# Earlier expert-output gather gated by a count of used tiles, and a re-spaced combine/projection/output tail shared by all engines

A Trainium2 kernel in raw Bass, reviewed for correctness before it was run.

## The reference

~~~python
import numpy as np
import jax
import jax.numpy as jnp
def _softmax(x, axis=-1):
    return jax.nn.softmax(x, axis=axis)
def _gelu(x):
    return jax.nn.gelu(x, approximate=True)
def _silu(x):
    return jax.nn.silu(x)
def _sigmoid(x):
    return jax.nn.sigmoid(x)
def _layernorm(x, axis=-1, eps=1e-05):
    m = jnp.mean(x, axis=axis, keepdims=True)
    v = jnp.var(x, axis=axis, keepdims=True)
    return (x - m) / jnp.sqrt(v + eps)
def _scatter_add(tgt, idx, src, axis=0):
    return tgt.at[idx].add(src)
def _segment_sum(src, seg, n):
    return jax.ops.segment_sum(src, seg, n)
kernel_name = 'mk_prb_d1_jaxref_r8_5eaeaf'
def setup_inputs(seed: int=0):
    np.random.seed(seed)
    _w = jnp.asarray
    def _L0_attn_setup():
        import jax, jax.numpy as jnp
        import numpy as np
        B, L, D_MODEL = (2, 128, 256)
        D_INNER, D_STATE, D_CONV, DT_RANK = (512, 16, 4, 128)
        def _scan_op(c1, c2):
            a1, b1 = c1
            a2, b2 = c2
            return (a1 * a2, a2 * b1 + b2)
        key = jax.random.key(seed)
        ks = jax.random.split(key, 12)
        s_in = 1.0 / np.sqrt(D_MODEL)
        s_xp = 1.0 / np.sqrt(D_INNER)
        hidden_states = jax.random.normal(ks[0], (B, L, D_MODEL), dtype=jnp.float32)
        in_proj_w = jax.random.uniform(ks[1], (2 * D_INNER, D_MODEL), minval=-s_in, maxval=s_in)
        conv_w = jax.random.uniform(ks[2], (D_INNER, D_CONV), minval=-0.5, maxval=0.5)
        conv_b = jax.random.uniform(ks[3], (D_INNER,), minval=-0.5, maxval=0.5)
        x_proj_w = jax.random.uniform(ks[4], (DT_RANK + 2 * D_STATE, D_INNER), minval=-s_xp, maxval=s_xp)
        dt_std = DT_RANK ** (-0.5)
        dt_proj_w = jax.random.uniform(ks[5], (D_INNER, DT_RANK), minval=-dt_std, maxval=dt_std)
        dt = jnp.exp(jax.random.uniform(ks[6], (D_INNER,)) * (np.log(0.1) - np.log(0.001)) + np.log(0.001))
        dt = jnp.clip(dt, 0.0001)
        dt_proj_b = dt + jnp.log(-jnp.expm1(-dt))
        A_log = jnp.log(jnp.tile(jnp.arange(1, D_STATE + 1, dtype=jnp.float32), (D_INNER, 1)))
        D = jnp.ones((D_INNER,), dtype=jnp.float32)
        out_proj_w = jax.random.uniform(ks[7], (D_MODEL, D_INNER), minval=-s_xp, maxval=s_xp)
        return {'hidden_states': hidden_states, 'in_proj_w': in_proj_w, 'conv_w': conv_w, 'conv_b': conv_b, 'x_proj_w': x_proj_w, 'dt_proj_w': dt_proj_w, 'dt_proj_b': dt_proj_b, 'A_log': A_log, 'D': D, 'out_proj_w': out_proj_w}
    _L0_attn_in = _L0_attn_setup()
    def _L0_ffn_setup():
        import jax, jax.numpy as jnp
        import numpy as np
        NUM_EXPERTS = 64
        TOP_K = 8
        HIDDEN = 256
        INTER = 128
        key = jax.random.key(seed)
        k1, k2, k3, k4 = jax.random.split(key, 4)
        scale = 1.0 / np.sqrt(HIDDEN)
        hidden_states = jax.random.normal(k1, (4, 256, HIDDEN), dtype=jnp.float32)
        gate_w = jax.random.normal(k2, (NUM_EXPERTS, HIDDEN), dtype=jnp.float32) * scale
        w13 = jax.random.normal(k3, (NUM_EXPERTS, 2 * INTER, HIDDEN), dtype=jnp.float32) * scale
        w2 = jax.random.normal(k4, (NUM_EXPERTS, HIDDEN, INTER), dtype=jnp.float32) * (1.0 / np.sqrt(INTER))
        return {'hidden_states': hidden_states, 'gate_w': gate_w, 'w13': w13, 'w2': w2}
    _L0_ffn_in = _L0_ffn_setup()
    _d = {'L0_attn_hidden_states': _L0_attn_in['hidden_states'], 'L0_attn_in_proj_w': _L0_attn_in['in_proj_w'], 'L0_attn_conv_w': _L0_attn_in['conv_w'], 'L0_attn_conv_b': _L0_attn_in['conv_b'], 'L0_attn_x_proj_w': _L0_attn_in['x_proj_w'], 'L0_attn_dt_proj_w': _L0_attn_in['dt_proj_w'], 'L0_attn_dt_proj_b': _L0_attn_in['dt_proj_b'], 'L0_attn_A_log': _L0_attn_in['A_log'], 'L0_attn_D': _L0_attn_in['D'], 'L0_attn_out_proj_w': _L0_attn_in['out_proj_w'], 'L0_ffn_gate_w': _L0_ffn_in['gate_w'], 'L0_ffn_w13': _L0_ffn_in['w13'], 'L0_ffn_w2': _L0_ffn_in['w2']}
    _x0 = _d['L0_attn_hidden_states']
    _d['L0_attn_hidden_states'] = jax.random.normal(jax.random.fold_in(jax.random.key(seed), 1), (2, 512, 256), dtype=_x0.dtype)
    del _x0
    return _d
def reference(L0_attn_hidden_states, L0_attn_in_proj_w, L0_attn_conv_w, L0_attn_conv_b, L0_attn_x_proj_w, L0_attn_dt_proj_w, L0_attn_dt_proj_b, L0_attn_A_log, L0_attn_D, L0_attn_out_proj_w, L0_ffn_gate_w, L0_ffn_w13, L0_ffn_w2):
    def _L0_attn_ref(hidden_states, in_proj_w, conv_w, conv_b, x_proj_w, dt_proj_w, dt_proj_b, A_log, D, out_proj_w):
        import jax, jax.numpy as jnp
        import numpy as np
        B, L, D_MODEL = (2, 128, 256)
        D_INNER, D_STATE, D_CONV, DT_RANK = (512, 16, 4, 128)
        def _scan_op(c1, c2):
            a1, b1 = c1
            a2, b2 = c2
            return (a1 * a2, a2 * b1 + b2)
        d_inner = conv_w.shape[0]
        d_conv = conv_w.shape[1]
        d_state = A_log.shape[1]
        dt_rank = dt_proj_w.shape[1]
        xz = jnp.einsum('bld,ed->ble', hidden_states, in_proj_w)
        x, z = jnp.split(xz, 2, axis=-1)
        x_t = x.transpose(0, 2, 1)
        kern = conv_w[:, None, :]
        x_c = jax.lax.conv_general_dilated(x_t, kern, window_strides=(1,), padding=[(d_conv - 1, 0)], feature_group_count=d_inner)
        x = (x_c + conv_b[None, :, None]).transpose(0, 2, 1)
        x = jax.nn.silu(x)
        x_dbl = jnp.einsum('bld,ed->ble', x, x_proj_w)
        dt = x_dbl[..., :dt_rank]
        Bm = x_dbl[..., dt_rank:dt_rank + d_state]
        Cm = x_dbl[..., dt_rank + d_state:]
        dt = jnp.einsum('blr,dr->bld', dt, dt_proj_w) + dt_proj_b
        dt = jax.nn.softplus(dt + dt_proj_b)
        A = -jnp.exp(A_log)
        deltaA = jnp.exp(dt[..., None] * A)
        deltaB_u = dt[..., None] * Bm[:, :, None, :] * x[..., None]
        _, states = jax.lax.associative_scan(_scan_op, (deltaA, deltaB_u), axis=1)
        y = jnp.sum(states * Cm[:, :, None, :], axis=-1) + x * D
        y = y * z
        return jnp.einsum('bld,ed->ble', y, out_proj_w)
    def _L0_ffn_ref(hidden_states, gate_w, w13, w2):
        import jax, jax.numpy as jnp
        import numpy as np
        NUM_EXPERTS = 64
        TOP_K = 8
        HIDDEN = 256
        INTER = 128
        orig_shape = hidden_states.shape
        x = hidden_states.reshape(-1, HIDDEN)
        logits = jnp.einsum('th,eh->te', x, gate_w)
        probs = jax.nn.softmax(logits, axis=-1)
        topk_w, topk_idx = jax.lax.top_k(probs, TOP_K)
        combine = (jax.nn.one_hot(topk_idx, NUM_EXPERTS, dtype=x.dtype) * topk_w[..., None]).sum(axis=1)
        def step(acc, inp):
            w13_e, w2_e, c = inp
            g = x @ w13_e[:INTER].T
            u = x @ w13_e[INTER:].T
            h = jax.nn.silu(g) * u
            o = h @ w2_e.T
            return (acc + c[:, None] * o, None)
        out0 = jnp.zeros_like(x)
        out, _ = jax.lax.scan(step, out0, (w13, w2, combine.T))
        return out.reshape(orig_shape)
    x = L0_attn_hidden_states
    xn = _layernorm(x, axis=-1)
    x = x + _L0_attn_ref(xn, L0_attn_in_proj_w, L0_attn_conv_w, L0_attn_conv_b, L0_attn_x_proj_w, L0_attn_dt_proj_w, L0_attn_dt_proj_b, L0_attn_A_log, L0_attn_D, L0_attn_out_proj_w) + _L0_ffn_ref(xn, L0_ffn_gate_w, L0_ffn_w13, L0_ffn_w2)
    return x
_drawn_inputs = setup_inputs
def setup_inputs(seed=0):
    import zlib
    import numpy as np
    out = dict(_drawn_inputs(seed))
    spreads = {'L0_attn_D': (1.0, 0.6)}
    factors = {'L0_attn_x_proj_w': 8.0,
     'L0_attn_dt_proj_w': 8.0,
     'L0_attn_dt_proj_b': 8.0,
     'L0_attn_A_log': 8.0}
    for name, (base, spread) in spreads.items():
        noise = np.random.default_rng([zlib.crc32(name.encode()), seed]).standard_normal(out[name].shape)
        drawn = base * np.exp(spread * noise) if base else spread * noise
        out[name] = jnp.asarray(drawn.astype(out[name].dtype))
    for name, factor in factors.items():
        out[name] = (out[name] * factor).astype(out[name].dtype)
    return out
~~~

## The kernel before

This version passed the check below.

Parts that the change does not touch are left out, as marked.

~~~python
from contextlib import ExitStack
import concourse.bass as bass
from concourse import mybir
F32 = mybir.dt.float32
BF16 = mybir.dt.bfloat16
I32 = mybir.dt.int32
U32 = mybir.dt.uint32
ALU = mybir.AluOpType
ACT = mybir.ActivationFunctionType
AX = mybir.AxisListType
P = 128
B, L, DM = 2, 512, 256
DI, NS, DC, R = 512, 16, 4, 128
E, K, INTER = 64, 8, 128
T = B * L
NT = T // P
KD = DM // P
DT = DI // P
G = B * DT
UNITS = G * NS
TILES = T * K // P + E
WGU = KD * 2 * INTER
WCOL = WGU + DM
PAIRS = TILES // 2
LAG = 4
EPS = 1e-5
C = 2
CW, CB, DTB, DSKIP, ALOG, NPAR = 0, DC, DC + 1, DC + 2, DC + 3, DC + 3 + NS
assert UNITS == P and TILES == 128 and NT == G and L == 512 and DM == 2 * P and 2 * INTER == DM
def program(nc, x, w_in, par, w_x, w_dt, w_out, w_gate, w_moe, out, bc_dram, slot_x, slot_y):
    with ExitStack() as ctx:
        def sb(name, shape, dt=F32):
            return ctx.enter_context(nc.sbuf_tensor(name, shape, dt))
        def sem(name):
            return ctx.enter_context(nc.semaphore(name))
# ... lines 36 to 73 left out
        m8 = sb("m8", [P, NT, K])
        k8 = sb("k8", [P, NT, K])
        c8 = sb("c8", [P, NT, K])
        slot = sb("slot", [P, NT * K], U32)
        slot_r = sb("slot_r", [P, NT * K], U32)
        half = sb("half", [P, 2, NT * K], U32)
        place = sb("place", [P, 2, NT * K], U32)
        n_tile = sb("n_tile", [E, 1])
        n_junk = sb("n_junk", [E, 8])
        base = sb("base", [E, 1])
        upto = sb("upto", [E, 1])
        tile_e = sb("tile_e", [1, TILES], I32)
        pair_e = sb("pair_e", [1, PAIRS], I32)
        xg = sb("xg", [P, 2, 2, DM])
        th = sb("th", [P, 2 * INTER])
        gt = sb("gt", [P, 2 * INTER])
        hp = sb("hp", [P, L])
        PS = [ctx.enter_context(nc.psum_tensor(f"bank{i}", [P, 512], F32)) for i in range(8)]
        xT = xw[:, 0].rearrange("p (k t) -> p k t", k=KD)
        win = xw[:, 1].rearrange("p (k e) -> p k e", k=KD)
        zeros = bc[:, 0:2].rearrange("p a b l -> p (a b l)")
        wflat = wring[0:E].rearrange("p a b -> p (a b)")
        cum, cmp = wflat[:, 0:T], wflat[:, T:T + TILES]
        bcs = dbu
        dtr = hc
# ... lines 99 to 105 left out
        ysb = x_sb[:, 4:8].rearrange("p (a b) d -> p a b d", a=2)
        hps = [hp[:], mask[:].rearrange("p t e -> p (t e)")]
        w_all = wring[:].rearrange("p a b -> p (a b)")
        diag = w_all[:, 0:2 * K * P].rearrange("p (k q) -> p k q", k=2 * K)
        whole = [w_all[:, i * L:(i + 1) * L] for i in range(6)]
        sp_e = [dA[:, 0], dA[:, 1]] + whole
        hc_first = whole + [wdt[:], xg[:, 0].rearrange("p j d -> p (j d)"), xg[:, 1].rearrange("p j d -> p (j d)"),
                            wx[:].rearrange("p t n -> p (t n)")[:, 0:L]] + [
            f[:].rearrange("p t e -> p (t e)") for f in (mask, prob, key)] + [hp[:], hc[:, 0], hc[:, 1]]
        hc_end = [hc[:, 0], hc[:, 1], xg[:, 0].rearrange("p j d -> p (j d)"), xg[:, 1].rearrange("p j d -> p (j d)")] + [
            f[:].rearrange("p t e -> p (t e)") for f in (prob, mask, key)] + [whole[4]]
        u_g = u[:].rearrange("p b d l -> p (b d) l")
        rows = [xw[:, 0].rearrange("p (k d) -> p k d", k=K),
                xw[:, 1].rearrange("p (k d) -> p k d", k=K),
                dt_sb[:, 0:DT].rearrange("p g l -> p (g l)").rearrange("p (k d) -> p k d", k=K),
                dtu[:, 0:DT].rearrange("p g l -> p (g l)").rearrange("p (k d) -> p k d", k=K)]
        room = xw[:].rearrange("p a b -> p (a b)")
        w_buf = [room[:, i * WCOL:(i + 1) * WCOL] for i in range(4)] + [wring[:, i] for i in range(4)]
        x_buf = [xg[:].rearrange("p a j d -> p (a j) d"), room[:, 4 * WCOL:4 * WCOL + 4 * DM].rearrange("p (j d) -> p j d", j=4)]
        Y_ACC, ROW, H, XT, GU, YT = PS[0], [PS[1], PS[2]], PS[3], PS[4], [PS[5], PS[6]], PS[7]
        def dA_light(n):
            return ROW[n % 2][:] if n % NS else dA[:, 0]
        OUT = [PS[i][:, 0:DM] for i in (4, 5, 6, 7, 1, 2, 4, 5)]
        ld_x, ld_x1, ld_gate, ld_in, ld_par, ld_wx, ld_wdt, ld_wout = map(
            sem, "ld_x ld_x1 ld_gate ld_in ld_par ld_wx ld_wdt ld_wout".split())
        consts, zset = sem("consts"), sem("zset")
        zeroed = sem("zeroed")
        ln, sd_ready = sem("ln"), sem("sd_ready")
        xt_ps, xt_ready = sem("xt_ps"), sem("xt_ready")
        pe_r, rt, ac_r = sem("pe_r"), sem("rt"), sem("ac_r")
        paired, ids = sem("paired"), sem("ids")
        in_ps, in_ready, in_tap = sem("in_ps"), sem("in_ready"), sem("in_tap")
        conv = [sem(f"conv{d}") for d in range(DT)]
        u_ready = sem("u_ready")
        bc_ps, bc_row, bc_st = map(sem, "bc_ps bc_row bc_st".split())
        bc_ld = [sem(f"bc_ld{q}") for q in range(NS // 4)]
        split, picked = sem("split"), sem("picked")
        row_ps = [sem("row_ps0"), sem("row_ps1")]
        row_ok = [sem("row_ok0"), sem("row_ok1")]
        dr_ps, dr_ready = sem("dr_ps"), sem("dr_ready")
        dt_ps, dt_abs, dt_max = sem("dt_ps"), sem("dt_abs"), sem("dt_max")
        sp_x, sp_s, sp_c, sp_ln, sp_v, a_exp, small = map(sem, "sp_x sp_s sp_c sp_ln sp_v a_exp small".split())
        scat, ld_res = sem("scat"), sem("ld_res")
# ... lines 149 to 164 left out
        CONSTS = 6
        RT_SUB, RT_PROB, RT_MAX, RT_REP, RT_MASK = 2, 5, 5 + NT, 5 + 2 * NT, 6 + 2 * NT
        RT_CUM0, RT_CUM, RT_NT, RT_BASE, RT_UPTO, RT_POS, RT_CMP, RT_KEY = range(RT_MASK + 1, RT_MASK + 9)
        RT_K8 = RT_KEY + NT
        RT_SLOT, RT_SLOT1, RT_TILE = RT_K8 + 1, RT_K8 + 2, RT_K8 + 3
        SP_STEPS = 3
        G1, GH, G2, G3 = 1, DT - 1, G - 2, G - 1
        QG = NS // 2
        RING, PART = 8, 4
        LIGHT = 3 * QG // 2
        V_HEAVY, V_LAST = (GH - G1) * LIGHT, (GH - G1) * LIGHT + 2 * QG
        assert V_LAST + (G2 - GH - 1) * LIGHT == PAIRS
        ZERO_DMAS = 16
        Z_BANK = [PS[i] for i in (0, 1, 2, 3, 1, 2, 4, 5)]
        PROJ = {9: (4, 0), 11: (4, 1), 13: (5, 0), 15: (5, 1), 17: (6, 0), 19: (6, 1), 21: (7, 0), 23: (7, 1),
                25: (6, 2), 27: (7, 2), 29: (4, 2), 30: (5, 2)}
        block = ctx.enter_context(nc.Block())
        def at(t, i):
            return t[:, bass.ds(i, 1)].rearrange("p a l -> p (a l)")
        @block.sync
        def _(sp):
            sp.dma_start(x_sb[:, 0:NT // 2], x_t[:, 0:NT // 2]).then_inc(ld_x, 16)
            sp.dma_start(x_sb[:, NT // 2:NT], x_t[:, NT // 2:NT]).then_inc(ld_x1, 16)
            sp.dma_start(wgate[:], w_gate.rearrange("(k p) e -> p k e", p=P)).then_inc(ld_gate, 16)
            sp.dma_start(win, w_in.rearrange("(k p) e -> p k e", p=P)).then_inc(ld_in, 16)
            sp.dma_start(pars[:], par.rearrange("(t p) n -> p t n", p=P)).then_inc(ld_par, 16)
# ... lines 191 to 203 left out
            for q in range(NS // 4):
                for c in range(2):
                    sp.dma_start(bc[:, 4 * q:4 * q + 4, c], bc_v[c, 4 * q:4 * q + 4].partition_broadcast(P)).then_inc(bc_ld[q], 16)
            sp.wait_ge(ids, 1)
            for j in range(2):
                sp.sem_inc(y_st[j], 16)
# ... lines 210 to 217 left out
            def store_y(o, j):
                sp.dma_start(slot_y_t[bass.ds(o, 1), j].rearrange("a p j d -> p (a j) d"), ysb[:, j]).then_inc(y_st[j], 16)
            sp.wait_ge(z_ps, G)
            for i in range(2):
                load_w(i, i)
            sp.wait_ge(scat, 16 * NT * K)
            sp.wait_ge(acc_ok, 3 * PART + C)
            for i in range(2):
                load_x(i, i)
            def steps(O, last=False):
                for i in range(4):
                    p = 4 * O + i
                    if not last and i % 2:
                        sp.wait_ge(t_ok, p + 1)
                        load_x(2 * O + i // 2 + 2, i // 2)
                    if not last or i < 2:
                        sp.wait_ge(ye_ok, p + 1 + C)
                        load_w(p + 2, (i + 2) % 4)
                    sp.wait_ge(yc_ok, p + 1 + C)
                    store_y(2 * O + i // 2, i % 2)
            with sp.Fori(0, PAIRS // 4 - 1) as O:
                steps(O)
            steps(PAIRS // 4 - 1, last=True)
            for j in range(2):
                sp.wait_ge(yc_ok, PAIRS + j + 1 + C)
                store_y(PAIRS // 2, j)
            sp.wait_ge(gu_ok, PAIRS + 1 + C)
            for j in range(2):
                sp.wait_ge(y_st[j], 16 * (PAIRS // 2 + 1) + 16)
            sp.dma_start(x_sb[:], x_t).then_inc(ld_res, 16)
            for t in range(NT):
                if t < NT - 1:
                    sp.wait_ge(cb_out, t + 1)
                else:
                    sp.wait_ge(fin, K + 1)
                sp.dma_start(out_t[:, t], x_sb[:, t]).then_inc(o_st, 16)
            sp.wait_ge(o_st, 16 * NT)
        @block.gpsimd
        def _(pool):
            nc.gpsimd.memset(zeros, 0.0).then_inc(zset, 1)
            nc.gpsimd.memset(ones[:], 1.0).then_inc(consts, 1)
            nc.gpsimd.memset(xpad[:, :, :, 0:DC - 1], 0.0).then_inc(consts, 1)
            nc.gpsimd.iota(thr[:], [[P, 8]], base=0, channel_multiplier=0,
                           allow_small_or_imprecise_dtypes=True).then_inc(consts, 1)
            nc.gpsimd.iota(tau[:], [[1, TILES]], base=0, channel_multiplier=0,
                           allow_small_or_imprecise_dtypes=True).then_inc(consts, 1)
            pool.wait_ge(consts, 4)
            nc.gpsimd.affine_select(out=ident[:], in_=ones[:], compare_op=ALU.is_equal, fill=0.0, base=0,
                                    pattern=[[-1, P]], channel_multiplier=1).then_inc(consts, 1)
            nc.gpsimd.affine_select(out=tri[:], in_=ones[0:E, 0:E], compare_op=ALU.is_gt, fill=0.0, base=0,
                                    pattern=[[1, E]], channel_multiplier=-1).then_inc(consts, 1)
            pool.wait_ge(consts, CONSTS)
            pool.wait_ge(rt, RT_SLOT)
            pool.wait_ge(zeroed, 16 * ZERO_DMAS)
            for t in range(NT):
                for k in range(K):
                    pool.indirect_dma_start(
                        slot_x, bass.IndirectOffsetOnAxis(ap=slot[:, t * K + k:t * K + k + 1], axis=0),
                        x_sb[:, t, :], None).then_inc(scat, 16)
            def spread_u(g, n, j):
                pool.wait_ge(scan_ok, g * NS + n + C - 1)
                pool.sem_inc(tick, 1)
                nc.gpsimd.tensor_tensor(dbu[:, j], at(dtu, g), bc[:, bass.ds(n, 1), 0].rearrange(
                    "p a l -> p (a l)"), ALU.mult).then_inc(dbu_ok, 1)
            def add_pair(r, j):
                pool.wait_ge(hc_ok, G1 * NS + 2 * r + 2 + C)
                pool.wait_ge(acc_ok, G1 * NS + 2 * r - 2 + C)
                nc.gpsimd.tensor_tensor(hps[j], hc[:, 0], hc[:, 1], ALU.add).then_inc(hp_ok, 1)
            def pairs(g, q):
                for i in range(2):
                    for j in range(2):
                        spread_u(g, 4 * q + 2 * i + j, j)
                    add_pair((g - G1) * QG + 2 * q + i - 1, 1 - i)
            with pool.Fori(G1, DT) as g:
                with pool.Fori(0, QG // 2) as q:
                    pairs(g, q)
            pool.wait_ge(row_ok[0], NS + 1)
            with pool.Fori(DT, G2) as g:
                with pool.Fori(0, QG // 2) as q:
                    pairs(g, q)
            add_pair((G2 - G1) * QG - 1, 1)
            for j in range(2):
                pool.wait_ge(y_st[j], 16 * (PAIRS // 2 + 1) + 16)
            pool.wait_ge(z_ps, G)
            pool.wait_ge(dA_ok, DT * NS)
            pool.wait_ge(dbu_ok, (DT - 1) * NS)
            pool.wait_ge(dbv_ok, NS)
            for t in range(NT):
                if t >= 4:
                    pool.wait_ge(cb_ok, K * (t - 2))
                for k in range(K):
                    pool.indirect_dma_start(
                        rows[t % 4][:, k, :], None, slot_y,
                        bass.IndirectOffsetOnAxis(ap=slot_r[:, t * K + k:t * K + k + 1], axis=0)).then_inc(g_ld[t % 4], 16)
        @block.vector
        def _(dve):
            def conv_block(d):
                dve.wait_ge(in_ready, 2 * d + 2)
                dve.wait_ge(in_tap, 2 * d + 2)
                for j in range(DC - 1):
                    if j:
                        dve.wait_ge(conv[d], j)
                    nc.vector.scalar_tensor_tensor(u[:, :, d], xpad[:, :, d, j:j + L], pars[:, d, CW + j:CW + j + 1],
                                                   u[:, :, d], ALU.mult, ALU.add).then_inc(conv[d], 1)
            for t in range(NT):
                if t % (NT // 2) == 0:
                    dve.wait_ge([ld_x, ld_x1][t // (NT // 2)], 16)
                nc.vector.bn_stats(stats[:, t], x_sb[:, t]).then_inc(ln, 1)
            dve.wait_ge(ln, NT)
            for t in range(NT):
                nc.vector.bn_aggr(mv[:, t], stats[:, t]).then_inc(ln, 1)
            dve.wait_ge(ln, 2 * NT)
            nc.vector.tensor_scalar(ve[:], mv[:, :, 1], EPS, None, ALU.add).then_inc(ln, 1)
            dve.wait_ge(sd_ready, 1)
            nc.vector.reciprocal(rstd[:], sd[:]).then_inc(ln, 1)
            dve.wait_ge(ln, 2 * NT + 2)
            for t in range(NT):
                nc.vector.tensor_scalar(x_sb[:, t], x_sb[:, t], mv[:, t, 0:1], rstd[:, t:t + 1],
                                        ALU.subtract, ALU.mult).then_inc(ln, 1)
            for h in range(2):
                dve.wait_ge(xt_ps, 2 * h + 1)
# ... lines 339 to 344 left out
            dve.wait_ge(ac_r, 1)
            nc.vector.tensor_reduce(sm[:], prob[:], AX.X, ALU.add).then_inc(rt, 1)
            dve.wait_ge(rt, 3)
            nc.vector.reciprocal(rs[:], sm[:]).then_inc(rt, 1)
            dve.wait_ge(rt, 4)
            nc.vector.tensor_tensor(prob[:], prob[:], rs[:].unsqueeze(2).broadcast_to([P, NT, E]), ALU.mult).then_inc(rt, 1)
            dve.wait_ge(rt, RT_PROB)
            for t in range(NT):
# ... lines 353 to 356 left out
            dve.wait_ge(rt, RT_REP)
            nc.vector.tensor_scalar(mask[:], mask[:], 0.0, None, ALU.is_lt).then_inc(rt, 1)
            dve.wait_ge(ld_par, 16)
            dve.wait_ge(consts, CONSTS)
# ... lines 361 to 363 left out
            zrow = zeros[0:E, 0:512]
            nc.vector.tensor_tensor_scan(cum[:, 0:512], zrow, PS[5][0:E, :], 0.0, ALU.add, ALU.add).then_inc(rt, 1)
            dve.wait_ge(rt, RT_CUM0)
            nc.vector.tensor_tensor_scan(cum[:, 512:1024], zrow, PS[6][0:E, :], cum[:, 511:512], ALU.add, ALU.add).then_inc(rt, 1)
            dve.wait_ge(rt, RT_CUM)
            nc.vector.tensor_scalar(n_junk[:], thr[:], cum[:, T - 1:T], None, ALU.is_lt, ALU.add,
                                    accum_out=n_tile[:]).then_inc(rt, 1)
            dve.wait_ge(pe_r, 3)
            nc.vector.tensor_scalar(base[:], PS[4][0:E, 0:1], float(P), None, ALU.mult).then_inc(rt, 1)
            dve.wait_ge(rt, RT_NT)
            nc.vector.tensor_tensor(upto[:], PS[4][0:E, 0:1], n_tile[:], ALU.add).then_inc(rt, 1)
            dve.wait_ge(rt, RT_BASE)
            nc.vector.tensor_scalar(cum, cum, base[:], None, ALU.add).then_inc(rt, 1)
            dve.wait_ge(rt, RT_UPTO)
            nc.vector.tensor_scalar(cmp, tau[:], upto[:], None, ALU.is_ge).then_inc(rt, 1)
            dve.wait_ge(pe_r, 4)
            nc.vector.tensor_tensor(key[:].rearrange("p t e -> p (t e)"), mask[:].rearrange("p t e -> p (t e)"),
                                    PS[7][:], ALU.mult).then_inc(rt, 1)
            dve.wait_ge(rt, RT_KEY)
            for t in range(NT):
# ... lines 384 to 387 left out
            for i, first in enumerate((-1.0, float(LAG * P - 1))):
                nc.vector.tensor_scalar(both[i], k8f, first, None, ALU.add).then_inc(paired, 1)
            for i in range(2):
                dve.wait_ge(paired, 2 if i == 0 else 4)
                nc.vector.tensor_scalar(half[:, i], both[i], 7, 3, ALU.logical_shift_right, ALU.bitwise_and).then_inc(paired, 1)
                nc.vector.tensor_scalar(place[:, i], both[i], P - 1, 2, ALU.bitwise_and, ALU.logical_shift_left).then_inc(paired, 1)
            for i in range(2):
                dve.wait_ge(paired, 6 + i)
                nc.vector.tensor_scalar(both[i], both[i], 9, 9, ALU.logical_shift_right, ALU.logical_shift_left).then_inc(paired, 1)
            for i in range(2):
                dve.wait_ge(paired, 8 + i)
                nc.vector.tensor_tensor(half[:, i], half[:, i], place[:, i], ALU.bitwise_or).then_inc(paired, 1)
            for i in range(2):
                dve.wait_ge(paired, 9 + i)
                nc.vector.tensor_tensor(both[i], both[i], half[:, i], ALU.bitwise_or).then_inc(rt, 1)
            dve.wait_ge(pe_r, 5)
            nc.vector.tensor_scalar(tile_e[:], PS[4][0:1, P:P + TILES], float(E - 1), None, ALU.min).then_inc(rt, 1)
            of_pair = tile_e[:].rearrange("a (p j) -> a p j", j=2)
            dve.wait_ge(rt, RT_TILE)
            nc.vector.scalar_tensor_tensor(pair_e[:], of_pair[:, :, 1], float(E), of_pair[:, :, 0], ALU.mult, ALU.add).then_inc(ids, 1)
            for d in range(1, DT):
                conv_block(d)
            nc.vector.tensor_tensor(pick[:], ident[0:3 * 2 * NS, 0:2 * NS], ident[0:3 * 2 * NS, 2 * NS:2 * 2 * NS], ALU.add).then_inc(picked, 1)
            def pick_key(t):
                nc.vector.tensor_tensor(picks, key[:, t:t + 2].unsqueeze(2).broadcast_to([P, 2, K, E]),
                                        k8[:, t:t + 2].unsqueeze(3).broadcast_to([P, 2, K, E]), ALU.is_equal).then_inc(c8_eq, 1)
            def pick_prob(t):
                dve.wait_ge(c8_eq, t // 2 + 1)
                nc.vector.tensor_tensor(picks, picks, prob[:, t:t + 2].unsqueeze(2).broadcast_to([P, 2, K, E]),
                                        ALU.mult).then_inc(c8_pr, 1)
            def weigh(t):
                dve.wait_ge(c8_pr, t // 2 + 1)
                nc.vector.tensor_reduce(c8[:, t:t + 2], picks, AX.X, ALU.add).then_inc(c8_ok, 1)
            for t in (0, 2, 4):
                if t:
# ... lines 423 to 427 left out
            for b in range(B):
                nc.vector.tensor_scalar(a_neg[:, b * DT:(b + 1) * DT], a_pos[:], -1.0, None, ALU.mult).then_inc(small, 1)
                nc.vector.tensor_copy(d_col[:, b * DT:(b + 1) * DT], pars[:, :, DSKIP:DSKIP + 1]).then_inc(small, 1)
            nc.vector.tensor_scalar(dtb2[:], pars[:, :, DTB:DTB + 1], 2.0, None, ALU.mult).then_inc(small, 1)
            dve.wait_ge(small, 5)
            dve.wait_ge(picked, 1)
            nc.vector.tensor_tensor(pick[:], pick[:], ident[0:3 * 2 * NS, 2 * 2 * NS:3 * 2 * NS], ALU.add).then_inc(picked, 1)
            dve.wait_ge(split, 1)
            nc.vector.tensor_tensor(rest[0:3 * 2 * NS], PS[3][0:3 * 2 * NS, :], parts[:], ALU.subtract).then_inc(split, 1)
# ... lines 437 to 442 left out
            def over_zero(g):
                dve.wait_ge(dt_abs, g + 1)
                nc.vector.tensor_scalar(dt_sb[:, g], PS[4 + g % 4][:], dtb2[:, g % DT], 0.0, ALU.add, ALU.max).then_inc(dt_max, 1)
            def plus_one(g):
                dve.wait_ge(sp_x, g + 1)
                nc.vector.tensor_scalar(sp_l[:, g], sp_e[g], 1.0, None, ALU.add).then_inc(sp_s, 1)
            def rounded(g):
                dve.wait_ge(sp_s, g + 1)
                nc.vector.scalar_tensor_tensor(sp_e[g], sp_l[:, g], -1.0, sp_e[g], ALU.add, ALU.subtract).then_inc(sp_c, 1)
            def softplus(g):
                dve.wait_ge(sp_ln, g + 1)
                nc.vector.tensor_tensor(sp_l[:, g], sp_l[:, g], sp_e[g], ALU.subtract).then_inc(sp_v, 1)
                dve.wait_ge(sp_v, SP_STEPS * g + 1)
                nc.vector.tensor_tensor(dt_sb[:, g], dt_sb[:, g], sp_l[:, g], ALU.add).then_inc(sp_v, 1)
                dve.wait_ge(sp_v, SP_STEPS * g + 2)
                nc.vector.tensor_tensor(dtu[:, g], dt_sb[:, g], u_g[:, g], ALU.mult).then_inc(sp_v, 1)
            for g in range(G):
                over_zero(g)
# ... lines 461 to 481 left out
            def spread_u(g, n, j):
                dve.wait_ge(scan_ok, g * NS + n + C - 1)
                nc.vector.tensor_tensor(dbu[:, j], at(dtu, g), bc[:, bass.ds(n, 1), 0].rearrange("p a l -> p (a l)"),
                                        ALU.mult).then_inc(dbv_ok, 1)
            def scan(g, n, j, fall=None):
                s = g * NS + n
                dve.wait_ge(dA_ok, s + 1)
# ... lines 489 to 500 left out
            def hidden(p, i):
# ... lines 502 to 506 left out
                nc.vector.scalar_tensor_tensor(hh[:, 2 - 2 * i:4 - 2 * i].rearrange("p a i -> p (a i)"), gt[:], 0.5,
                                               bank[:, 2 * INTER:4 * INTER], ALU.mult, ALU.mult).then_inc(hh_ok, 1)
            def pair0(g, q, count, ring, after=None):
                for j in range(2):
                    n = 2 * q + j
                    if n % PART == 0 and g and (n >= RING or g == G3):
                        dve.wait_ge(acc_ok, g * NS + n - RING + PART + C)
                    dve.wait_ge(dbv_ok, count + n + 1)
                    scan(g, n, j)
# ... lines 516 to 544 left out
            def row_c(m):
                dve.wait_ge(row_ps[1], m + 1)
                dve.wait_ge(hc_ok, (DT - 1) * NS + m + 1 + C)
                nc.vector.tensor_copy(bc[:, bass.ds(m, 1), 1].rearrange("p a l -> p (a l)"), ROW[1][:]).then_inc(row_ok[1], 1)
            def heavy(q, rows):
                for j in range(2):
                    n = 2 * q + j
# ... lines 552 to 557 left out
                    if rows:
                        row_c(n - 2)
            dve.wait_ge(acc_ok, 3 * PART + C)
            dve.wait_ge(z_ok, G)
            with dve.Fori(G1, GH) as g:
# ... lines 563 to 573 left out
            spread_u(G2, 0, 0)
            dve.wait_ge(hp_ok, (G2 - G1) * QG + 1)
            dve.wait_ge(t_ok, PAIRS)
            dve.wait_ge(ye_ok, PAIRS + 2 + C)
            pair0(G2, 0, NS, hc_end)
            finish_group(G2 - 1)
            for q in range(1, QG - 1):
                pair0(G2, q, NS, hc_end)
            pair0(G2, QG - 1, NS, hc_end, (G3,))
            pair0(G3, 0, 2 * NS, hc_end)
            finish_group(G2)
            for q in range(1, QG - 1):
                pair0(G3, q, 2 * NS, hc_end)
            pair0(G3, QG - 1, 2 * NS, hc_end, ())
            finish_group(G3)
            t = NT - 1
            dve.wait_ge(ld_res, 16)
            dve.wait_ge(g_ld[t % 4], (t // 4 + 1) * 16 * K)
            for k in range(K):
                if k:
                    dve.wait_ge(fin, k)
                nc.vector.scalar_tensor_tensor(x_sb[:, t], rows[t % 4][:, k], c8[:, t, k:k + 1], x_sb[:, t],
                                               ALU.mult, ALU.add).then_inc(fin, 1)
            dve.wait_ge(fin, K)
            dve.wait_ge(o_ps, 4)
            nc.vector.tensor_tensor(x_sb[:, t], x_sb[:, t], OUT[t], ALU.add).then_inc(fin, 1)
        @block.scalar
        def _(act):
            act.wait_ge(ln, 2 * NT + 1)
            nc.scalar.activation(sd[:], ve[:], ACT.Sqrt).then_inc(sd_ready, 1)
            for h in range(2):
                act.wait_ge(xt_ps, 2 * h + 2)
                nc.scalar.copy(xT[:, 1, h * 512:(h + 1) * 512], PS[2 * h + 1][:]).then_inc(xt_ready, 1)
            act.wait_ge(ld_par, 16)
            nc.scalar.activation(a_pos[:], pars[:, :, ALOG:ALOG + NS], ACT.Exp).then_inc(a_exp, 1)
            act.wait_ge(rt, RT_SUB)
            nc.scalar.activation(prob[:], prob[:], ACT.Exp).then_inc(ac_r, 1)
            act.wait_ge(consts, CONSTS)
# ... lines 612 to 628 left out
            def keep_z(g):
                act.wait_ge(z_ps, g + 1)
                nc.scalar.copy(z_sb[:, g], Z_BANK[g][:]).then_inc(z_ok, 1)
            act.wait_ge(small, 5)
# ... lines 633 to 643 left out
            for s_ in (xc_ok, yc_ok):
                act.sem_inc(s_, C)
            def decay(g, n, j, fall=None):
                act.wait_ge(scan_ok, g * NS + n + C - 1)
                act.sem_inc(tick, 1)
# ... lines 649 to 654 left out
            def take_x(p, i):
                act.wait_ge(t_ok, p + 1)
                act.wait_ge(gu_ok, p + C)
                nc.scalar.copy(xTs[:, i].rearrange("p b d -> p (b d)"), XT[:]).then_inc(xc_ok, 1)
# ... lines 659 to 662 left out
            def take_y(p, i, half):
                act.wait_ge(ye_ok, p + C + 1)
                act.wait_ge(y_st[i], half * 16 + 16)
                nc.scalar.copy(ysb[:, i].rearrange("p b d -> p (b d)"), YT[:]).then_inc(yc_ok, 1)
            def row_b(m):
# ... lines 668 to 671 left out
            def light(g, p, half):
                for m in range(LIGHT):
# ... lines 674 to 684 left out
                    take_y(p + m, m % 2, half + m // 2)
            def heavy(q, rows, after=None):
                for j in range(2):
                    n = 2 * q + j
# ... lines 689 to 704 left out
            heavy(QG - 1, True, (GH + 1, 0))
            for m in range(NS - 2, NS):
                row_b(m)
            act.wait_ge(row_ok[1], NS + 1)
            with act.Fori(GH + 1, G2) as g:
                light(g, (g - GH - 1) * LIGHT + V_LAST, (g - GH - 1) * (LIGHT // 2) + V_LAST // 2)
            decay(G2, 1, 1)
            tanh(PAIRS, 0)
            for j in range(2):
                take_y(PAIRS + j, j, PAIRS // 2)
            act.wait_ge(c8_ok, NT // 2)
            act.wait_ge(ye_ok, PAIRS + 2 + C)
            with act.Fori(1, NS // 4 + 1) as q:
                for j in range(2):
                    decay(G2, 2 * q + j, j)
            def output(t):
                nc.scalar.copy(x_sb[:, t], OUT[t]).then_inc(cb_out, 1)
            for t in range(NT - 1):
                for i in range(4):
                    s = 4 * (t + 2) + i + 2
                    if s < 2 * NS:
                        decay(G2 + s // NS, s % NS, s % 2)
                    if i == 1 and 1 <= t <= 4:
                        act.wait_ge(cb_ok, t * K + K)
                        output(t - 1)
                    for k in (2 * i, 2 * i + 1):
                        if t:
                            act.wait_ge(cb_ok, (t - 1) * K + k + 1)
                        nc.scalar.activation(diag[:, t % 2 * K + k], ident[:], ACT.Copy, scale=c8[:, t, k:k + 1]).then_inc(dg_ok, 1)
            for t in range(4, NT - 1):
                act.wait_ge(o_ps, t - 3)
                output(t)
        @block.tensor
        def _(pe):
            pe.wait_ge(consts, CONSTS)
            for h in range(2):
                pe.wait_ge(ln, 2 * NT + 2 + (h + 1) * NT // 2)
                for k in range(KD):
                    for t in range(NT // 2):
                        mm = nc.tensor.transpose(PS[2 * h + k][:, t * P:(t + 1) * P],
                                                 x_sb[:, h * NT // 2 + t, k * P:(k + 1) * P], ident[:])
                    mm.then_inc(xt_ps, 1)
# ... lines 747 to 776 left out
            pe.wait_ge(rt, RT_CMP)
            nc.tensor.matmul(PS[4][0:1, P:P + TILES], ones[0:E, 0:1], cmp, start=True, stop=True).then_inc(pe_r, 1)
            project_in(6)
            project_in(7)
# ... lines 781 to 840 left out
            def fetch(O, i):
# ... lines 842 to 844 left out
                for j in range(2):
                    for k in range(KD):
                        mm = nc.tensor.transpose(XT[:, (2 * j + k) * P:(2 * j + k + 1) * P],
                                                 x_buf[i // 2][:, 2 * (i % 2) + j, k * P:(k + 1) * P], ident[:])
                mm.then_inc(t_ok, 1)
            def gate_up(O, i):
                p = 4 * O + i
# ... lines 852 to 861 left out
            def down(O, i):
# ... lines 863 to 865 left out
                for j in range(2):
                    mm = nc.tensor.matmul(YT[:, j * DM:(j + 1) * DM], hh[:, 2 * (i % 2) + j],
                                          w_buf[(2 * i + 4) % 8 + j][:, WGU:], start=True, stop=True)
                mm.then_inc(ye_ok, 1)
            def step(O, i):
                fetch(O, i)
                gate_up(O, i)
                down(O, i)
            def sum_pair(r, j, g=None):
                pe.wait_ge(hp_ok, r + 2)
                if g is not None:
# ... lines 877 to 906 left out
            with pe.Fori(GH + 1, G2) as g:
                light(g, (g - GH - 1) * (LIGHT // 4) + V_LAST // 4)
            pe.wait_ge(xc_ok, PAIRS + C)
            gate_up(PAIRS // 4, 0)
            down(PAIRS // 4, 0)
            sum_pair((G2 - G1) * QG - 1, 1)
            down(PAIRS // 4, 1)
            def combine(t, ks):
                if ks[0] == 0:
                    nc.tensor.matmul(OUT[t], ident[:], x_sb[:, t], start=False, stop=False)
                    pe.wait_ge(g_ld[t % 4], (t // 4 + 1) * 16 * K)
                for k in ks:
                    pe.wait_ge(dg_ok, t * K + k + 1)
                    nc.tensor.matmul(OUT[t], diag[:, t % 2 * K + k], rows[t % 4][:, k], start=False,
                                     stop=(k == K - 1 and t < 4)).then_inc(cb_ok, 1)
            def project_out(t, k):
                b, c = t // (L // P), t % (L // P)
                return nc.tensor.matmul(OUT[t], u[:, b, k, c * P:(c + 1) * P], wout[:, k], start=(k == 0),
                                        stop=(k == DT - 1 and t >= 4))
            pe.wait_ge(ld_wout, 16)
            pe.wait_ge(yz_ok, DT)
            pe.wait_ge(hh_ok, PAIRS + 1 + C)
            for n in range(NS // 2):
                sum_states(G2, n, hc_end, PART if n % PART == PART - 1 else 0)
                if n == 6:
                    pe.wait_ge(yc_ok, PAIRS + 2 + C)
                for k in (n % 2 * 2, n % 2 * 2 + 1):
                    project_out(n // 2, k)
            pe.wait_ge(ld_res, 16)
            for s in range(NS // 2, 2 * NS):
                n, i = s % NS, s % 4
                sum_states(G2 + s // NS, n, hc_end, PART if n % PART == PART - 1 else 0)
                combine(s // 4 - 2, (2 * i, 2 * i + 1))
                if s in PROJ:
                    t, k = PROJ[s]
                    pe.wait_ge(yz_ok, DT + k + 1)
                    if k == 0:
                        if t >= 6:
                            pe.wait_ge(cb_out, t - 5)
                        else:
                            pe.wait_ge(row_ok[t - 4], NS + 1)
                    project_out(t, k)
            combine(NT - 2, range(K))
            pe.wait_ge(yz_ok, G)
            for t in range(4, NT):
                project_out(t, DT - 1).then_inc(o_ps, 1)
def kernel(**inputs):
    import numpy as np
    import concourse.bacc as bacc
    from concourse.bass_utils import run_bass_kernel_spmd as run
    a = {k: np.asarray(v) for k, v in inputs.items()}
    x = a["L0_attn_hidden_states"].reshape(T, DM)
    par = np.concatenate([a["L0_attn_conv_w"], a["L0_attn_conv_b"][:, None], a["L0_attn_dt_proj_b"][:, None],
                          a["L0_attn_D"][:, None], a["L0_attn_A_log"]], axis=1)
    w_x = a["L0_attn_x_proj_w"].T
    w13 = a["L0_ffn_w13"].transpose(0, 2, 1)
    w13 = w13.reshape(E, KD, P, 2 * INTER).transpose(0, 2, 1, 3).reshape(E, P, KD * 2 * INTER)
# ... lines 964 to 971 left out
    args = [nc.dram_tensor(k, v.shape, F32, kind="ExternalInput").ap() for k, v in arrays.items()]
    out = nc.dram_tensor("out", (T, DM), F32, kind="ExternalOutput").ap()
    bc_dram = nc.dram_tensor("bc_dram", (2 * NS, L), F32).ap()
    slot_x = nc.dram_tensor("slot_x", (TILES * P, DM), F32).ap()
    slot_y = nc.dram_tensor("slot_y", ((TILES + LAG) * P, DM), F32).ap()
# ... lines 977 to 980 left out
~~~

## The change

The gather of expert outputs no longer waits for every store to `slot_y`. The vector engine counts the tiles that hold tokens and turns the count into a semaphore threshold, and the Pool queue waits only for that. The first two row buffers move to dead `dt_sb`/`dtu` space so that they do not wait for the weight buffers. The combine matmuls start at state 6, run three per state and now cover all eight token tiles, and ACT and DVE split the last four output copies.

~~~diff
--- before.py
+++ after.py
@@ -82,8 +82,11 @@
         n_junk = sb("n_junk", [E, 8])
         base = sb("base", [E, 1])
         upto = sb("upto", [E, 1])
         tile_e = sb("tile_e", [1, TILES], I32)
+        t_sum = sb("t_sum", [1, 1])
+        t_up = sb("t_up", [1, 1], I32)
+        stores = sb("stores", [1, 1], I32)
         pair_e = sb("pair_e", [1, PAIRS], I32)
         xg = sb("xg", [P, 2, 2, DM])
         th = sb("th", [P, 2 * INTER])
         gt = sb("gt", [P, 2 * INTER])
@@ -114,12 +117,12 @@
             f[:].rearrange("p t e -> p (t e)") for f in (mask, prob, key)] + [hp[:], hc[:, 0], hc[:, 1]]
         hc_end = [hc[:, 0], hc[:, 1], xg[:, 0].rearrange("p j d -> p (j d)"), xg[:, 1].rearrange("p j d -> p (j d)")] + [
             f[:].rearrange("p t e -> p (t e)") for f in (prob, mask, key)] + [whole[4]]
         u_g = u[:].rearrange("p b d l -> p (b d) l")
-        rows = [xw[:, 0].rearrange("p (k d) -> p k d", k=K),
-                xw[:, 1].rearrange("p (k d) -> p k d", k=K),
-                dt_sb[:, 0:DT].rearrange("p g l -> p (g l)").rearrange("p (k d) -> p k d", k=K),
-                dtu[:, 0:DT].rearrange("p g l -> p (g l)").rearrange("p (k d) -> p k d", k=K)]
+        rows = [dt_sb[:, 0:DT].rearrange("p g l -> p (g l)").rearrange("p (k d) -> p k d", k=K),
+                dtu[:, 0:DT].rearrange("p g l -> p (g l)").rearrange("p (k d) -> p k d", k=K),
+                xw[:, 0].rearrange("p (k d) -> p k d", k=K),
+                xw[:, 1].rearrange("p (k d) -> p k d", k=K)]
         room = xw[:].rearrange("p a b -> p (a b)")
         w_buf = [room[:, i * WCOL:(i + 1) * WCOL] for i in range(4)] + [wring[:, i] for i in range(4)]
         x_buf = [xg[:].rearrange("p a j d -> p (a j) d"), room[:, 4 * WCOL:4 * WCOL + 4 * DM].rearrange("p (j d) -> p j d", j=4)]
         Y_ACC, ROW, H, XT, GU, YT = PS[0], [PS[1], PS[2]], PS[3], PS[4], [PS[5], PS[6]], PS[7]
@@ -132,9 +135,9 @@
         zeroed = sem("zeroed")
         ln, sd_ready = sem("ln"), sem("sd_ready")
         xt_ps, xt_ready = sem("xt_ps"), sem("xt_ready")
         pe_r, rt, ac_r = sem("pe_r"), sem("rt"), sem("ac_r")
-        paired, ids = sem("paired"), sem("ids")
+        paired, ids, counted = sem("paired"), sem("ids"), sem("counted")
         in_ps, in_ready, in_tap = sem("in_ps"), sem("in_ready"), sem("in_tap")
         conv = [sem(f"conv{d}") for d in range(DT)]
         u_ready = sem("u_ready")
         bc_ps, bc_row, bc_st = map(sem, "bc_ps bc_row bc_st".split())
@@ -174,8 +177,9 @@
         LIGHT = 3 * QG // 2
         V_HEAVY, V_LAST = (GH - G1) * LIGHT, (GH - G1) * LIGHT + 2 * QG
         assert V_LAST + (G2 - GH - 1) * LIGHT == PAIRS
         ZERO_DMAS = 16
+        FIRST = 6
         Z_BANK = [PS[i] for i in (0, 1, 2, 3, 1, 2, 4, 5)]
         PROJ = {9: (4, 0), 11: (4, 1), 13: (5, 0), 15: (5, 1), 17: (6, 0), 19: (6, 1), 21: (7, 0), 23: (7, 1),
                 25: (6, 2), 27: (7, 2), 29: (4, 2), 30: (5, 2)}
         block = ctx.enter_context(nc.Block())
@@ -245,12 +249,12 @@
             for j in range(2):
                 sp.wait_ge(y_st[j], 16 * (PAIRS // 2 + 1) + 16)
             sp.dma_start(x_sb[:], x_t).then_inc(ld_res, 16)
             for t in range(NT):
-                if t < NT - 1:
-                    sp.wait_ge(cb_out, t + 1)
+                if t in (5, 7):
+                    sp.wait_ge(fin, t // 2 - 1)
                 else:
-                    sp.wait_ge(fin, K + 1)
+                    sp.wait_ge(cb_out, t + 1 if t < 5 else NT - 2)
                 sp.dma_start(out_t[:, t], x_sb[:, t]).then_inc(o_st, 16)
             sp.wait_ge(o_st, 16 * NT)
         @block.gpsimd
         def _(pool):
@@ -295,15 +299,20 @@
             with pool.Fori(DT, G2) as g:
                 with pool.Fori(0, QG // 2) as q:
                     pairs(g, q)
             add_pair((G2 - G1) * QG - 1, 1)
-            for j in range(2):
-                pool.wait_ge(y_st[j], 16 * (PAIRS // 2 + 1) + 16)
-            pool.wait_ge(z_ps, G)
             pool.wait_ge(dA_ok, DT * NS)
             pool.wait_ge(dbu_ok, (DT - 1) * NS)
             pool.wait_ge(dbv_ok, NS)
-            for t in range(NT):
+            pool.wait_ge(counted, 3)
+            landed = pool.value_load(stores[0:1, 0:1], min_val=16, max_val=16 * (PAIRS // 2 + 1) + 16)
+            for j in range(2):
+                pool.wait_ge(y_st[j], landed)
+            for t in range(NT):
+                if t == 2:
+                    pool.wait_ge(t_ok, PAIRS)
+                    pool.wait_ge(ye_ok, PAIRS + 2 + C)
+                    pool.wait_ge(z_ps, G)
                 if t >= 4:
                     pool.wait_ge(cb_ok, K * (t - 2))
                 for k in range(K):
                     pool.indirect_dma_start(
@@ -401,11 +410,17 @@
                 dve.wait_ge(paired, 9 + i)
                 nc.vector.tensor_tensor(both[i], both[i], half[:, i], ALU.bitwise_or).then_inc(rt, 1)
             dve.wait_ge(pe_r, 5)
             nc.vector.tensor_scalar(tile_e[:], PS[4][0:1, P:P + TILES], float(E - 1), None, ALU.min).then_inc(rt, 1)
+            nc.vector.tensor_scalar(tau[0:1], PS[4][0:1, P:P + TILES], float(E), None, ALU.is_lt, ALU.add,
+                                    accum_out=t_sum[:]).then_inc(counted, 1)
             of_pair = tile_e[:].rearrange("a (p j) -> a p j", j=2)
             dve.wait_ge(rt, RT_TILE)
             nc.vector.scalar_tensor_tensor(pair_e[:], of_pair[:, :, 1], float(E), of_pair[:, :, 0], ALU.mult, ALU.add).then_inc(ids, 1)
+            dve.wait_ge(counted, 1)
+            nc.vector.tensor_scalar(t_up[:], t_sum[:], 11.0, None, ALU.add).then_inc(counted, 1)
+            dve.wait_ge(counted, 2)
+            nc.vector.tensor_scalar(stores[:], t_up[:], 2, 4, ALU.logical_shift_right, ALU.logical_shift_left).then_inc(counted, 1)
             for d in range(1, DT):
                 conv_block(d)
             nc.vector.tensor_tensor(pick[:], ident[0:3 * 2 * NS, 0:2 * NS], ident[0:3 * 2 * NS, 2 * NS:2 * 2 * NS], ALU.add).then_inc(picked, 1)
             def pick_key(t):
@@ -585,19 +600,11 @@
             for q in range(1, QG - 1):
                 pair0(G3, q, 2 * NS, hc_end)
             pair0(G3, QG - 1, 2 * NS, hc_end, ())
             finish_group(G3)
-            t = NT - 1
-            dve.wait_ge(ld_res, 16)
-            dve.wait_ge(g_ld[t % 4], (t // 4 + 1) * 16 * K)
-            for k in range(K):
-                if k:
-                    dve.wait_ge(fin, k)
-                nc.vector.scalar_tensor_tensor(x_sb[:, t], rows[t % 4][:, k], c8[:, t, k:k + 1], x_sb[:, t],
-                                               ALU.mult, ALU.add).then_inc(fin, 1)
-            dve.wait_ge(fin, K)
-            dve.wait_ge(o_ps, 4)
-            nc.vector.tensor_tensor(x_sb[:, t], x_sb[:, t], OUT[t], ALU.add).then_inc(fin, 1)
+            for t in (5, 7):
+                dve.wait_ge(o_ps, t - 3)
+                nc.vector.tensor_copy(x_sb[:, t], OUT[t]).then_inc(fin, 1)
         @block.scalar
         def _(act):
             act.wait_ge(ln, 2 * NT + 1)
             nc.scalar.activation(sd[:], ve[:], ACT.Sqrt).then_inc(sd_ready, 1)
@@ -713,26 +720,26 @@
             for j in range(2):
                 take_y(PAIRS + j, j, PAIRS // 2)
             act.wait_ge(c8_ok, NT // 2)
             act.wait_ge(ye_ok, PAIRS + 2 + C)
-            with act.Fori(1, NS // 4 + 1) as q:
+            with act.Fori(1, NS // 4) as q:
                 for j in range(2):
                     decay(G2, 2 * q + j, j)
             def output(t):
                 nc.scalar.copy(x_sb[:, t], OUT[t]).then_inc(cb_out, 1)
-            for t in range(NT - 1):
-                for i in range(4):
-                    s = 4 * (t + 2) + i + 2
+            for t in range(NT):
+                for i in range(3):
+                    s = 3 * t + i + 8
                     if s < 2 * NS:
                         decay(G2 + s // NS, s % NS, s % 2)
                     if i == 1 and 1 <= t <= 4:
                         act.wait_ge(cb_ok, t * K + K)
                         output(t - 1)
-                    for k in (2 * i, 2 * i + 1):
+                    for k in range(3 * i, min(3 * i + 3, K)):
                         if t:
                             act.wait_ge(cb_ok, (t - 1) * K + k + 1)
                         nc.scalar.activation(diag[:, t % 2 * K + k], ident[:], ACT.Copy, scale=c8[:, t, k:k + 1]).then_inc(dg_ok, 1)
-            for t in range(4, NT - 1):
+            for t in (4, 6):
                 act.wait_ge(o_ps, t - 3)
                 output(t)
         @block.tensor
         def _(pe):
@@ -925,19 +932,21 @@
                                         stop=(k == DT - 1 and t >= 4))
             pe.wait_ge(ld_wout, 16)
             pe.wait_ge(yz_ok, DT)
             pe.wait_ge(hh_ok, PAIRS + 1 + C)
-            for n in range(NS // 2):
-                sum_states(G2, n, hc_end, PART if n % PART == PART - 1 else 0)
-                if n == 6:
+            for s in range(2 * NS):
+                n = s % NS
+                if s == FIRST:
+                    pe.wait_ge(ld_res, 16)
+                sum_states(G2 + s // NS, n, hc_end, PART if n % PART == PART - 1 else 0)
+                if s == 6:
                     pe.wait_ge(yc_ok, PAIRS + 2 + C)
-                for k in (n % 2 * 2, n % 2 * 2 + 1):
-                    project_out(n // 2, k)
-            pe.wait_ge(ld_res, 16)
-            for s in range(NS // 2, 2 * NS):
-                n, i = s % NS, s % 4
-                sum_states(G2 + s // NS, n, hc_end, PART if n % PART == PART - 1 else 0)
-                combine(s // 4 - 2, (2 * i, 2 * i + 1))
+                if s < NS // 2:
+                    for k in (s % 2 * 2, s % 2 * 2 + 1):
+                        project_out(s // 2, k)
+                if FIRST <= s < FIRST + 3 * NT:
+                    i = (s - FIRST) % 3
+                    combine((s - FIRST) // 3, range(3 * i, min(3 * i + 3, K)))
                 if s in PROJ:
                     t, k = PROJ[s]
                     pe.wait_ge(yz_ok, DT + k + 1)
                     if k == 0:
@@ -945,11 +954,10 @@
                             pe.wait_ge(cb_out, t - 5)
                         else:
                             pe.wait_ge(row_ok[t - 4], NS + 1)
                     project_out(t, k)
-            combine(NT - 2, range(K))
             pe.wait_ge(yz_ok, G)
-            for t in range(4, NT):
+            for t in (4, 5, 6, 7):
                 project_out(t, DT - 1).then_inc(o_ps, 1)
 def kernel(**inputs):
     import numpy as np
     import concourse.bacc as bacc
~~~

## The check

The check is the build for the chip, then a run in the instruction-level simulator with its race detector on. The run must end, and the outputs must be finite and agree with the reference within bounds. The ways it can end:

A. it passes
B. a data race: two accesses to the same memory (SBUF, PSUM or DRAM) that nothing orders, a PSUM bank conflict among them
C. a semaphore race: a wait that different increments can meet, or an increment or clear that is not ordered with a wait and can change what the wait sees
D. deadlock or hang: instructions wait on each other for ever, whether the build finds the cycle, the simulator stops, or the run times out
E. NaN or inf turns up in an output or on the way
F. wrong values: finite, but they differ from the reference by more than the check allows
G. a read of memory that was never written or still holds another tile's data, or an access out of bounds
H. the build refuses the kernel: no space, an operand or instruction that the hardware rules do not allow, or a check of the builder such as low-precision accumulation
I. the chip stops the program with an error

## The review, before the run

**Threshold.** Step `p` stores pair `p-2`, since `down` reads `w_buf[(2*i+4)%8+j]` and LAG is 4 tiles. With the initial `sem_inc(y_st[j], 16)`, pair q has landed at `16*(q//2+3)`. For `ts` used tiles the last pair is `(ts-1)//2`, so `16*((ts-1)//4+3) = 16*((ts+11)//4)` is needed. `11.0`, shift right 2, shift left 4 gives exactly that. At ts=128 it is 544, the old full wait, so it can always be met. `tile >= upto` sums to E only past the last expert, so `is_lt E` counts used tiles.

**Partial DMA increments.** `take_y` waits on `y_st[i]` before refilling `ysb[:, i]`, so each `y_st[j]` has one store in flight. The lower wait cannot be met by fragments of two stores.

**Gather beside late stores.** Later stores write only unused tiles, at row addresses disjoint from the gathered rows. This is safe if the detector follows the actual indirect rows. The 64 unordered scatters into `slot_x` in the passing version suggest that it does, though same-queue treatment could also explain them. This place deserves the least trust.

**Count chain.** `counted` 1, 2 and 3 order `t_sum`, `t_up`, `stores` and the Pool load. `rt` numbering is untouched. `tau[0:1]` is overwritten after `pe_r` 5, which follows its `cmp` read.

`PS[4]` gains a second DVE read after the `RT_TILE` increment. The visible next use is dt projection into `PS[4 + g % 4]`, which depends on convolutions issued later on DVE. The PE lines between are hidden, so a small doubt remains.

**Row buffers.** `rows[0]` and `rows[1]` keep the old guards `dA_ok >= 64`, `dbu_ok >= 48` and `dbv_ok >= 16`, which cover groups 0–3. `rows[2]` and `rows[3]` lie in `xw`. Before t=2 Pool waits `t_ok` PAIRS (`x_buf`), `ye_ok` PAIRS+2+C (last weight read, in PE order) and `z_ps` G.

Reuse at t>=4 waits `cb_ok >= K*(t-2)`. The unchanged `output(t-1)` wait of `t*K+K` would deadlock the old version unless `cb_ok` starts at K. Hence this wait means `combine(t-4)` is finished.

**Schedule.**
- ACT decays are n=1, then 2..7 from `Fori(1, NS // 4)`, then `3*t+i+8` = 8..31, each once.
- PE combines t at s = 6+3t to 8+3t, so tile 7 ends at s=29. The k ranges 0–2, 3–5 and 6–7 match ACT's diag order.
- Decay s needs scan s-2. At trip (t,i) that needs sums no later than 3t+i+1 (at (4,0) and (4,1) the sum at s=15, through `finish_group(G2)`), and combines before them use diags from trip t-2 or earlier.
- Diag reuse needs `combine(t-2)` at s=3t+i, with decays issued through 3t+i+8.
- `output(t-1)` needs PE s=3t+5, with decays through 3t+9 issued.
- At s=16 the group turnover needs scan 17, whose decay is first in trip (3,0). No cycle was found.
- `ld_res` at s=6 needs only final stores, fed by `take_y` calls that ACT issues before those decays.

**PSUM.** The first projection precedes each combine: tile 4 at s=9 before 18, 5 at 13 before 21, 6 at 17 before 24, 7 at 21 before 27. The Trainium skill's PSUM page says a starting matmul clears the whole bank's written-bits in the quadrants it touches. `OUT[6]` and `OUT[7]` reuse banks 4 and 5 only after `cb_out` 1 and 2. Final projections raise `o_ps` in order 4, 5, 6, 7, and the waits 1, 2, 3, 4 match, on different banks.

**Outputs.** `cb_out` reaches 6 for tiles 0–4 and 6, and `fin` reaches 2 for 5 and 7. SP waits 1..5, `fin` 1, 6, `fin` 2. The `x_sb` copies follow PE's residual reads.

**Build and numerics.** The accumulate form and int shifts have precedents in the kernel, with only a few bytes of new SBUF. Tile 7 now uses the same fp32 matmul path as tiles 0–6.

Chances: A 75%, B 10%, C 4%, D 4%, E 1%, F 1%, G 1%, H 4%, I 0%.

Forecast: A

## The result

The version passed the check.

## An earlier try

An earlier version of this change was refused by the build:

~~~text
AssertionError: ran out of SBUF while allocating tensor hp (dt.float32[128, 512]); need 2048B, have 1600B (base=227744, top=229344)
  line 986, in kernel: program(nc, *args, out, bc_dram, slot_x, slot_y)
  line 94, in program: hp = sb("hp", [P, L])
  line 33, in sb: return ctx.enter_context(nc.sbuf_tensor(name, shape, dt))
~~~

From that version to this one:

~~~diff
--- before.py
+++ after.py
@@ -77,21 +77,20 @@
         slot = sb("slot", [P, NT * K], U32)
         slot_r = sb("slot_r", [P, NT * K], U32)
         half = sb("half", [P, 2, NT * K], U32)
         place = sb("place", [P, 2, NT * K], U32)
         n_tile = sb("n_tile", [E, 1])
         n_junk = sb("n_junk", [E, 8])
         base = sb("base", [E, 1])
         upto = sb("upto", [E, 1])
         tile_e = sb("tile_e", [1, TILES], I32)
-        t_junk = sb("t_junk", [1, TILES])
         t_sum = sb("t_sum", [1, 1])
-        t_up = sb("t_up", [1, 1], U32)
+        t_up = sb("t_up", [1, 1], I32)
         stores = sb("stores", [1, 1], I32)
         pair_e = sb("pair_e", [1, PAIRS], I32)
         xg = sb("xg", [P, 2, 2, DM])
         th = sb("th", [P, 2 * INTER])
         gt = sb("gt", [P, 2 * INTER])
         hp = sb("hp", [P, L])
         PS = [ctx.enter_context(nc.psum_tensor(f"bank{i}", [P, 512], F32)) for i in range(8)]
         xT = xw[:, 0].rearrange("p (k t) -> p k t", k=KD)
         win = xw[:, 1].rearrange("p (k e) -> p k e", k=KD)
@@ -406,19 +405,19 @@
                 nc.vector.tensor_scalar(both[i], both[i], 9, 9, ALU.logical_shift_right, ALU.logical_shift_left).then_inc(paired, 1)
             for i in range(2):
                 dve.wait_ge(paired, 8 + i)
                 nc.vector.tensor_tensor(half[:, i], half[:, i], place[:, i], ALU.bitwise_or).then_inc(paired, 1)
             for i in range(2):
                 dve.wait_ge(paired, 9 + i)
                 nc.vector.tensor_tensor(both[i], both[i], half[:, i], ALU.bitwise_or).then_inc(rt, 1)
             dve.wait_ge(pe_r, 5)
             nc.vector.tensor_scalar(tile_e[:], PS[4][0:1, P:P + TILES], float(E - 1), None, ALU.min).then_inc(rt, 1)
-            nc.vector.tensor_scalar(t_junk[:], PS[4][0:1, P:P + TILES], float(E), None, ALU.is_lt, ALU.add,
+            nc.vector.tensor_scalar(tau[0:1], PS[4][0:1, P:P + TILES], float(E), None, ALU.is_lt, ALU.add,
                                     accum_out=t_sum[:]).then_inc(counted, 1)
             of_pair = tile_e[:].rearrange("a (p j) -> a p j", j=2)
             dve.wait_ge(rt, RT_TILE)
             nc.vector.scalar_tensor_tensor(pair_e[:], of_pair[:, :, 1], float(E), of_pair[:, :, 0], ALU.mult, ALU.add).then_inc(ids, 1)
             dve.wait_ge(counted, 1)
             nc.vector.tensor_scalar(t_up[:], t_sum[:], 11.0, None, ALU.add).then_inc(counted, 1)
             dve.wait_ge(counted, 2)
             nc.vector.tensor_scalar(stores[:], t_up[:], 2, 4, ALU.logical_shift_right, ALU.logical_shift_left).then_inc(counted, 1)
             for d in range(1, DT):
~~~

## Which parts matter

Each of these was run through the same check:

- the change without its part at lines 299 to 405 (from `for j in range(2):`) of the kernel before: deadlocked ("DeadlockException: Deadlock detected! / simulate(): machine quiescent with 49 timeline(s) still parked — deadlock: /   core 0 I-1162: parked on SemWait { wait: SyncWait { sync_type: semaphore, id: 120, ant_name: Some("counted"), wait_mode: sem_ge_imm, wait_value: Some(1), wait_reg: None }, receive_overhead_ns: 7 }")
- the change without its part at lines 408 to 599 (from `for d in range(1, DT):`) of the kernel before: deadlocked ("DeadlockException: Deadlock detected! / simulate(): machine quiescent with 9 timeline(s) still parked — deadlock: /   core 0 I-2334: parked on SemWait { wait: SyncWait { sync_type: semaphore, id: 162, ant_name: Some("acc_ok"), wait_mode: sem_ge_imm, wait_value: Some(106), wait_reg: None }, receive_overhead_ns: 11 }")

## Why

**Threshold.** Used tiles run from 0 to ts-1. `down` reads `w_buf[(2 * i + 4) % 8 + j]`, so step p stores pair p-2. With the initial `sp.sem_inc(y_st[j], 16)`, pair q has landed once its `y_st` reaches 16*(q//2+3). The last used pair is (ts-1)//2, which needs 16*((ts-1)//4+3) = 16*((ts+11)//4). The constant `11.0` and the shifts 2 and 4 compute exactly this. At ts=128 it is 544, the old full wait. A constant 4 lower would shorten each half's wait by one store, which is too early for the half that holds the last used pair (not run).

A partial increment cannot meet the wait. `take_y` waits on `y_st[i]` before it refills `ysb[:, i]`, so each semaphore has one store in flight.

**The `counted` chain.** The accumulate gives 1, `t_up` gives 2 and `stores` gives 3, and Pool waits for 3 before `value_load`. The runs decide that these pieces belong together:
- Without the accumulate and the Pool edit, the run parks on `counted` at value 1. That is `dve.wait_ge(counted, 1)`, whose only possible first increment had been removed.
- Without the two later count instructions and the DVE tail edit, `counted` stops at 1, and Pool never passes `pool.wait_ge(counted, 3)` to gather.

The second run names a different wait, `acc_ok` at 106. In the visible code this matches `pair0(G2, ...)` at n=12: 96+12-8+4+2. PE reaches s=6, sums that state and enters `combine(0, ...)`, which waits on `g_ld[0]`. The sum at s=7, which carries the next `PART` increment, comes later in PE order. So DVE waits for PE, PE for Pool, and Pool for increments that do not exist. The tool printed only the `acc_ok` wait; the other positions are read from code. On that reading the gather gates PE from s=6 on, and through it the later scans; before the change the combine gated PE in the same way from s=8.

**No cycle in the full version.** Between its last `add_pair`, which serves an earlier group, and its first gather, Pool needs only earlier groups (`dA_ok` 64, `dbu_ok` 48, `dbv_ok` 16), the stores and the count. The diagonals for the combine at s follow decay s+2, which needs scan s, as the sum at s does. Decays are n=1, then 2..7, then `3 * t + i + 8` = 8..31. Leaving `Fori(1, NS // 4 + 1)` would issue 8 and 9 twice (not run).

**Row buffers.** `rows[0]` and `rows[1]` lie over groups 0–3 of `dt_sb` and `dtu`, closed by the three counts above. `rows[2]` and `rows[3]` lie in `xw`, so `t_ok`, `ye_ok` and `z_ps` stand before t=2. Without the reordering, `rows[0]` would share `xw` with live weight buffers.

**Outputs.** `cb_out` reaches 6 (tiles 0–4 and 6) and `fin` reaches 2 (tiles 5 and 7). SP waits for exactly these. The old `t + 1` at tile 6 would ask for 7 and hang (not run). DVE no longer waits on `ld_res`, but PE does before its first combine, and `o_ps` follows that.

**SBUF.** The earlier try was 448 bytes short at `hp`. `t_junk` is 128 fp32, or 512 bytes. Writing the unwanted result into `tau[0:1]` removes it, leaving about 64 bytes if nothing is rounded. The overwrite is safe because `pe_r` 5 follows the `cmp` that read `tau`.

**Not settled.** No run varied the threshold, the buffer order or the schedule alone, and the check's inputs give one tile count. The reason for `t_up` becoming I32 is not shown. Whether the race detector follows the rows of an indirect gather, or excuses that pair otherwise, is not shown. Some PE lines between the second `PS[4]` read and the next write to that bank are left out; only the clean run speaks for them.

## On a chip

The gather now reads `slot_y` while stores to other rows of it may still be in flight. Its safety on a chip rests on the computed threshold, on the rows being disjoint, on the code's one store in flight per `y_st` and on the rule in the Trainium skill's "DMA: Bandwidth & Descriptors" that only a full completion increment means the data has landed. No chip run is shown, and neither is any gain in time.

## The review in hindsight

The forecast was right. Deciding it were the threshold derived as `16*((ts+11)//4)`, the check that `take_y` keeps one store in flight, and the trip count placing the combine at s against decay s+2.

Inferring from the unchanged `output(t-1)` wait that `cb_ok` starts at K was reasonable (the deadlock argument alone forces only a start of at least K-2), and it made the row reuse at t>=4 checkable. The doubt over gathering beside late stores was fairly placed; the pass does not say how the detector treats it.

One real gap is "with only a few bytes of new SBUF". The claim is true, but the free space was never set against it. The earlier try shows that a single 512-byte scratch row was already too much. The left-out allocations made the total impossible to add up, so the line should have been marked open rather than safe.

The PSUM paragraph checked first projections only for tiles 4–7. Tiles 0–3 also hold: their projections start at s=0, 2, 4 and 6, and their combines at 6, 9, 12 and 15.

## What to carry to other kernels

When a full completion wait is replaced by a computed one, derive the threshold from the store order, check that it equals the old wait at the largest count, and make sure that it cannot be met by fragments of later DMAs, as here, where each `y_st` has only one store in flight. When work that waits on a gather moves earlier in a loop that feeds another engine, follow the chain again: here a missing count showed up as a DVE wait on `acc_ok`, far from the semaphore at fault. A discarded elementwise output still takes SBUF, so in a nearly full kernel write it over a dead buffer whose last reader is ordered.
